# A change to a kernel

A Trainium2 kernel in raw Bass. Each change is traced through the code before it is run; then its result is given, and at the end why.

## The inputs

The reference program's inputs, by name, type and shape:

~~~text
x: float32 [4, 256, 256]
ctx_1024: float32 [4, 4096, 256]
L0_xattn_Wq: float32 [256, 256]
L0_xattn_bq: float32 [256]
L0_xattn_Wk: float32 [256, 256]
L0_xattn_bk: float32 [256]
L0_xattn_Wv: float32 [256, 256]
L0_xattn_bv: float32 [256]
L0_xattn_Wh: float32 [256, 256]
L0_xattn_bh: float32 [256]
L0_attn_Wqkv: float32 [256, 768]
L0_attn_bqkv: float32 [768]
L0_attn_Wout: float32 [256, 256]
L0_attn_bout: float32 [256]
L0_attn_omega: float32 [2, 16, 16, 32]
L0_attn_quad_nodes: float32 [2]
L0_attn_quad_weights: float32 [2]
L0_ffn_w_gate: int32 [768, 256]
L0_ffn_w_up: int32 [768, 256]
L0_ffn_w_down: int32 [256, 768]
~~~

## The kernel

This version passes the check below. Parts that the changes do not touch are left out, as marked.

~~~python
import concourse.bass as bass
from concourse import mybir
from contextlib import ExitStack
FP32 = mybir.dt.float32
FP32R = mybir.dt.float32r
BF16 = mybir.dt.bfloat16
INT32 = mybir.dt.int32
ALU = mybir.AluOpType
ACT = mybir.ActivationFunctionType
AX = mybir.AxisListType
B, S, D = 4, 256, 256
T = 4096
H = 16
DH = D // H
P = 128
CI = D // P
ST = S // P
CH = 512
NCH = T // CH
TT = CH // P
GH = 4
G = H // GH
STEPS = TT * G
PAIRS = TT // 2
QUAD = 2 * 2
M, R = 32, 2
F = R * M
HID = 768
HB = HID // P
EPS = 1e-5
ROOT_SEED, ROOT_STEPS = float(0x5F3759DF), 3
QUANT = 1.0 / 127.0
# ... lines 33 to 35 left out
HALF = H // CI
ROWS = P // 2
# ... lines 38 to 45 left out
DEN_LEAST, DEN_MOST = 2.0 ** -40, 2.0 ** 40
# ... lines 47 to 51 left out
SETUP_STEP = 5 * STEPS
UNITS = {0: ("k", 0, 0), 1: ("k", 0, 1), 4: ("k", 1, 0), 5: ("k", 1, 1),
         8: ("v", 0, 0), 10: ("v", 1, 0), 12: ("v", 2, 0), 13: ("v", 3, 0)}
VECTOR_ONLY = ("ln0", "kbd0", "kbd1", "qcopy", "qcopy0", "fullmax", "o", "ss0", "ss1", "norm0", "norm1",
               *(f"gate{k}" for k in range(HB)))
HEAD = ["ln0", "ln0T", "q", "kbd0", "max0", "max1", "kbd1", "max2", "max3", "maxT"]
# ... lines 58 to 74 stand in the diff
WIDE_QUADS = {AT[n] // QUAD for n in WIDE}
ACT_BEHIND = {n: 1 - AT[n] % 2 if AT[n] // QUAD in WIDE_QUADS else QUAD - 1 - AT[n] % QUAD for n in FEATS + GATES}
NEEDS = {"maxT": "max3", "oT0": "o", "oT1": "o", "qk1": "ln1T", "v": "ln1T", "qkT0": "norm0", "qkT1": "norm1",
         **{n: "qkT1" for n in FEATS}, **{f"A{p}": "qkT1" for p in range(H // 2)},
         **{f"pv{g}": f"A{2 * g + 1}" for g in range(G)}, "o2T0": "pv3", "o2T1": "pv3",
         **{f"gu{k}": f"gate{k - 2}" if k >= 2 else "ln2T" for k in range(HB)},
         **{f"max{n}": f"kbd{n // 2}" for n in range(4)}}
class Signals(dict):
# ... lines 83 to 93 left out
    def __init__(self, sem, prefix, head):
        for name in self.NAMES:
            self[name] = sem(prefix + name)
        self["k_stacked"] = [sem(prefix + "k_stacked0"), sem(prefix + "k_stacked1")]
# ... lines 98 to 103 left out
    def at(self, kind, clock, name):
        heads, tails, is_tail = clock
# ... lines 106 to 114 left out
    def ready(self, clock, name, banks):
        stages, products = self.stages["operand"][clock[2]], self.stages["product"][clock[2]]
        i, k = stages.index(name), products.index(name)
        need = NEEDS.get(name)
        i = stages.index(need) if need in stages else i - 1
        if k >= banks:
            i = max(i, stages.index(products[k - banks]))
        return self.at("operand", clock, stages[i])
class Interleaved(Signals):
    def __init__(self, sem, prefix):
        super().__init__(sem, prefix, HEAD)
# ... lines 126 to 132 stand in the diff
            self.rank[kind] = {s: i + 1 for i, s in enumerate(members)}
    def at(self, kind, clock, name):
        return self.rank[kind][(clock[1] if clock[2] else clock[0], name)]
    def ready(self, clock, name, banks):
        batch = clock[1] if clock[2] else clock[0]
        mine = TAIL if clock[2] else HEAD
        need = NEEDS.get(name) or mine[mine.index(name) - 1]
        least = self.rank["operand"][(batch, need)]
        products = [s for s in self.order if s in self.rank["product"]]
# ... lines 142 to 147 left out
BS = NCH * STEPS
STACKED = 16 * SLOTS
Q_STACKED = 16 * SLOTS
def stages_of(b, step):
    tails = [(b - 1, n) for n in TAIL if b and AT[n] == step]
    heads = [(b + 1, n) for n in HEAD if b + 1 < B and HEAD_AT[n] == step]
    return tails + heads
def perceiver(nc, x, ctxT, wqT, bq, wkT, bk, wvT, bv, whT, bh, wqkv, bqkv, wout, bout,
              omega, nodes, weights, wgT, wuT, wdT, out):
    ctx = ExitStack()
    with ctx:
        def sb(name, shape, dt=FP32):
            return ctx.enter_context(nc.sbuf_tensor(name, shape, dt))
        def sem(name):
            return ctx.enter_context(nc.semaphore(name))
# ... lines 163 to 166 left out
        oscr = scratch("oscr", [H, S, DH], FP32)
        wk = [sb("wk_hi", [P, CI, D], FP32R), sb("wk_lo", [P, CI, D], FP32R)]
        wv = [sb("wv_hi", [P, CI, D], FP32R), sb("wv_lo", [P, CI, D], FP32R)]
        wq_sb, wh_sb, wout_sb = sb("wq_sb", [P, CI, D]), sb("wh_sb", [P, CI, D]), sb("wout_sb", [P, CI, D])
        wqkv_sb = sb("wqkv_sb", [P, CI, 3 * D])
        wg_r, wu_r, wd_sb = sb("wg", [P, CI, HID], FP32R), sb("wu", [P, CI, HID], FP32R), sb("wd_sb", [P, HB, D])
        om_sb = sb("om_sb", [P, CI, P])
# ... lines 174 to 177 left out
        bh_sb, bout_sb = sb("bh_sb", [P, D]), sb("bout_sb", [P, D])
        bqkv_sb = sb("bqkv_sb", [P, 3 * D])
        node, weight = sb("node", [P, 1]), sb("weight", [P, 1])
        node_neg, clip_most, clip_least = sb("node_neg", [P, 1]), sb("clip_most", [P, 1]), sb("clip_least", [P, 1])
        node_amp = sb("node_amp", [P, R])
        feat_weight = sb("feat_weight", [P, 1])
        head_mask = sb("head_mask", [P, H // 2])
        half_power, root_power = sb("half_power", [P, ST]), sb("root_power", [P, R])
        ident = sb("ident", [P, P])
        ident_heads = sb("ident_heads", [P, DH, HALF])[:, :, :]
        causal = sb("causal", [P, 3 * P])
# ... lines 189 to 202 left out
        den_in = sb("den_in", [P, 2, H])
        den_ok = sb("den_ok", [P, 2])
        verdict, verdict_int = sb("verdict", [1, 1]), sb("verdict_int", [1, 1], INT32)
        xs, xn = sb("xs", [P, ST, D]), sb("xn", [P, ST, D])
        xh, xhT = sb("xh", [P, ST, D]), sb("xhT", [P, CI, S])
        xT = sb("xT", [P, CI, S])
        stats, mv = sb("stats", [P, ST, 6]), sb("mv", [P, ST, 2])
        veps, rstd = sb("veps", [P, ST]), sb("rstd", [P, ST])
        rden = sb("rden", [P, H])
        y = sb("y", [P, ST, D])
        chunk_max = y[:, 0, :].rearrange("p (t h c) -> p t h c", t=ST, c=NCH)
        qk = sb("qk", [P, ST, 2 * D])
        o_sb = qk[:, :, :].rearrange("p t (g s) -> p (t g) s", s=S)
        v1 = sb("v1", [P, ST, H, DH + 1])
        ss, rnorm = sb("ss", [P, ST, 2 * H]), sb("rnorm", [P, ST, 2 * H])
        qkT = sb("qkT", [P, 4, S])
        feat = sb("feat", [P, 2, 2, 2, S])
        kfeat = sb("kfeat", [P, 2, 2, S])
        amat = sb("amat", [P, GH, 3 * P])
# ... lines 222 to 226 left out
        hid = flat_amat.rearrange("p (k s) -> p k s", s=S)
        x_parts = [sb("x_hi", [P, CI, S], FP32R)[:, :, :], sb("x_lo", [P, CI, S], FP32R)[:, :, :]]
        gate_e, up = kfeat[:, 0, :, :], kfeat[:, 1, :, :]
        wstage = feat_flat
        wq_rows = kfeat_flat[:, 0:CI * D]
        ps_s = [ctx.enter_context(nc.psum_tensor(f"ps_s{i}", [P, 1024], FP32)) for i in range(2)]
        ps_o = ctx.enter_context(nc.psum_tensor("ps_o", [P, 1024], FP32))
        ps_pa = ctx.enter_context(nc.psum_tensor("ps_pa", [P, 1024], FP32))
        ps_p, ps_a = ps_pa[:, 0:512], ps_pa[:, 512:1024]
        wk_in, wq_in, wv_in, b_in, late_in, om_in, i_in, w_ready = (
            sem(n) for n in ("wk_in", "wq_in", "wv_in", "b_in", "late_in", "om_in", "i_in", "w_ready"))
        b_turned, bv_in, wq_turned = sem("b_turned"), sem("bv_in"), sem("wq_turned")
        setup_dve, setup_pool, setup_pow = sem("setup_dve"), sem("setup_pool"), sem("setup_pow")
        hot_made, hot_rows, hot_in = sem("hot_made"), sem("hot_rows"), sem("hot_in")
# ... lines 241 to 246 stand in the diff
            with eng.Fori(0, NCH // 2 - 1) as c:
                body(c * 2 + (p0 + 1), 1, c + p0 // 2, False, False)
                body(c * 2 + (p0 + 2), 0, c + (p0 // 2 + 1), False, False)
            body(p0 + NCH - 1, 1, p0 // 2 + NCH // 2 - 1, False, True)
        def bank_of(c, name, clock, alone):
            if not alone or name == "down":
                return ps_pa[:, :] if name in WIDE else ps_a
            if alone == "head":
# ... lines 255 to 266 left out
        def tail_of(b):
            return (b + 2, b, True)
# ... lines 269 to 279 left out
        def _(sp):
# ... lines 281 to 296 left out
            def write_key_half(c, q, par, j):
                wait_all((c["k_out"], q * 2 + (j + (2 if c is general else 1))))
                sp.dma_start(kscr[par][:, j, :, :].rearrange("i p t -> p i t"),
                             kparts[:, :, j, :].bitcast(FP32)).then_inc(c["k_written"], 16)
# ... lines 301 to 335 left out
            def write_output(c, clock):
                wait_all((c["operand"], c.at("operand", clock, "oT1")))
                for t in range(ST):
                    sp.dma_start(oscr[:, t * P:(t + 1) * P, :].rearrange("h s d -> s h d"),
                                 y[:, t, :].rearrange("p (h d) -> p h d", h=H)).then_inc(c["o_written"], 16)
            def regroup_output(c, tails):
                wait_all((c["o_written"], tails * 32 + 32))
                sp.dma_start(y[:, :, :], oscr.rearrange("(t a) (u s) d -> (a u) t (s d)", t=ST, u=S // DH)
                             ).then_inc(c["o_in"], 16)
            def store(c, clock, b):
                b = address(b)
                wait_all((c["operand"], c.at("operand", clock, "down")))
                sp.dma_start(out[bass.ds(b, 1), :, :].rearrange("b (i p) d -> p (b i) d", p=P),
                             y[:, :, :]).then_inc(c["stored"], 16)
            sp.dma_start(wstage[:, 0:CI * D].rearrange("p (i n) -> p i n", i=CI), wr(wkT)).then_inc(wk_in, 16)
            load_ctx(fast, NCH, 0)
            load_head(fast, 0)
            sp.dma_start(b_rows[:, 0:CI], bq).then_inc(b_in, 16)
            sp.dma_start(b_rows[:, CI:2 * CI], bk).then_inc(b_in, 16)
            sp.dma_start(wq_rows.rearrange("p (i n) -> p i n", i=CI), wr(wqT)).then_inc(wq_in, 16)
            sp.dma_start(wstage[:, CI * D:2 * CI * D].rearrange("p (i n) -> p i n", i=CI), wr(wvT)).then_inc(wv_in, 16)
# ... lines 357 to 360 left out
            sp.wait_ge(hot_rows, 1)
# ... lines 362 to 369 left out
            sp.wait_ge(hot_in, 16)
# ... lines 371 to 373 left out
            for b in range(B):
                for p in range(NCH):
# ... lines 376 to 378 left out
                    if p == 0 and b:
                        load_x(fast, b - 1,
                               *([(fast["operand"], fast.at("operand", tail_of(b - 2), "down"))] if b > 1 else []))
                        write_output(fast, tail_of(b - 1))
                        regroup_output(fast, b - 1)
                    if q + 3 < B * NCH:
# ... lines 385 to 406 stand in the diff
                c = general
                sp.sem_inc(c["stored"], 16)
                load_ctx(c, 2 * NCH, 0)
                load_ctx(c, 2 * NCH, 1)
                write_keys(c, 0, 0)
                stack_keys(c, 0, 0)
                with sp.Fori(0, B) as b:
                    load_head(c, b, (c["stored"], b * 16 + 16))
# ... lines 415 to 439 left out
                sp.wait_ge(c["stored"], B * 16 + 16)
                sp.wait_ge(c["k_stacked"][0], (B * NCH + 1) * STACKED)
# ... lines 442 to 444 left out
        def _(pe):
            mm = nc.tensor.matmul
            unit_out, wide_out = [None], [0]
            def project(c, unit, q, par, bank=ps_p):
                kind, j, part = unit
# ... lines 450 to 520 left out
            def stage(c, name, clock, alone):
# ... lines 522 to 568 left out
                elif kind == "feat":
                    for i in range(2):
                        for e in range(2):
                            at, pair = e * 512 + i * S, 2 * n + e
                            rows32 = slice(pair % 4 * 32, pair % 4 * 32 + 32)
                            last = mm(bank[:, at:at + S], om_sb[rows32, pair // 4, :], qkT[rows32, 2 * i + pair // 4, :],
                                      start=True, stop=True, skip_group_check=True)
                elif kind == "A":
                    f = n // 2
                    pe.wait_ge(c["kfeat"], c.at("kfeat", clock, f"feat{f}"))
                    for first, at in ((0, 0), (P, S)):
                        for e in range(2):
                            rows64 = slice(e * ROWS, (e + 1) * ROWS)
# ... lines 582 to 598 left out
                last.then_inc(c["product"], 1)
            def down_part(c, k, bank, clock=None):
                if clock is not None:
                    pe.wait_ge(c["operand"], c.at("operand", clock, f"gate{k}"))
                for t in range(ST):
                    last = mm(bank[:, t * D:(t + 1) * D], hid[:, k, t * P:(t + 1) * P], wd_sb[:, k, :],
                              start=k + t == 0, stop=k == HB - 1, skip_group_check=True)
                return last
            def warm(bank, count):
                for _ in range(count):
# ... lines 609 to 616 stand in the diff
                        stage(c, name, clock, alone)
            def value_product(c, n, s, par, starts, stops, vtile):
                i, g = s // G, s % G
                pe.wait_ge(c["exp_done"], n + (3 if c is general else 1))
                if c is general and g == 0:
                    pe.wait_ge(c["v_ready"], vtile + 2)
                elif c is fast and s % (STEPS // PAIRS) == 0:
# ... lines 624 to 630 left out
                last.then_inc(c["pv_done"], 1)
            def score(c, s, par, queries):
                i, g = s // G, s % G
                for j in (0, 2, 1, 3):
                    half, u = divmod(head_of_step(g, j), HALF)
                    rows = slice(half * ROWS, (half + 1) * ROWS)
# ... lines 637 to 639 left out
            def attend_pass(c, batch, q, n0, vt, stacked, par, first, last_chunk, next_values):
                pe.wait_ge(c["k_stacked"][par], stacked * STACKED + STACKED)
                for s in range(STEPS):
                    pe.wait_ge(c["exp_done"], n0 + (s + 1))
                    if first and s == 0:
                        pe.wait_ge(c["q_ready"], batch * G + G)
# ... lines 646 to 700 left out
            for b in range(B):
                for p in range(NCH):
# ... lines 703 to 712 left out
                    for s in range(0, STEPS, QUAD):
# ... lines 714 to 721 left out
                        else:
                            for t in (0, 1):
                                fast_scores(b, q, s + t)
                            values_up_to(n)
                            for t in (2, 3):
                                fast_scores(b, q, s + t)
# ... lines 728 to 738 stand in the diff
                c = general
                pe.sem_inc(c["pv_done"], NPROB)
                for unit in UNITS.values():
                    if unit[0] == "k":
                        project_free(c, unit, 0, 0)
                        project(c, unit, 0, 0)
                with pe.Fori(0, B) as b:
                    products(c, ["ln0T", "q"], head_general(b))
                    def maximum_pass(p, par, half, first, last_chunk):
# ... lines 748 to 751 left out
                        for s in range(STEPS):
                            t, hp = s // (H // 2), s % (H // 2)
                            pe.wait_ge(c["mreduced"], n0 + (s + 1))
                            for j in range(2):
                                h = 2 * hp + j
                                half, u = divmod(h, HALF)
                                rows = slice(half * ROWS, (half + 1) * ROWS)
# ... lines 759 to 774 left out
        def _(pool):
# ... lines 776 to 804 left out
            pool.dma_start(wqkv_sb[:, :, :], wr(wqkv)).then_inc(late_in, 16)
            for h in range(H):
                row, col = (h % 8) * DH, (h % 2) * F
                pool.dma_start(om_sb[row:row + DH, h // 8, col:col + F],
                             omega[h * DH:(h + 1) * DH, :]).then_inc(om_in, 16)
# ... lines 810 to 815 left out
            pool.dma_start(wd_sb[:, :, :].bitcast(INT32), wr(wdT)).then_inc(i_in, 16)
            def weighted(c, f, clock):
                pool.wait_ge(c["acted"], c.at("acted", clock, f"feat{f}"))
                pool.tensor_tensor(kfeat[:, f % 2, :, :], feat[:, f % 2, :, 1, :],
                                   feat_weight[:, :].unsqueeze(2).to_broadcast([P, 2, S]), ALU.mult
                                   ).then_inc(c["kfeat"], 1)
            def stage(c, name, clock):
                if name in FEATS:
                    weighted(c, FEATS.index(name), clock)
                elif name in ("ln0", "wh", "wout"):
                    power(c, name, clock)
            pool.wait_ge(setup_pow, 1)
            pool.tensor_tensor(node_amp[:, :], node_amp[:, :], root_power[:, :], ALU.pow).then_inc(setup_pow, 1)
            for b in range(B):
# ... lines 830 to 837 stand in the diff
                with pool.Fori(0, B) as b:
                    power(general, "ln0", head_general(b))
                    for name in TAIL:
                        stage(general, name, tail_general(b))
        @block.scalar
        def _(act):
            def probabilities(c, n, s):
                act.wait_ge(c["scores"], n + 1)
                act.wait_ge(c["pv_done"], n + 1)
                nc.scalar.activation(probs[s % NPROB][:, :], ps_s[s % 2][:, :], ACT.Exp,
                                     scale=float(DH) ** -0.5).then_inc(c["exp_done"], 1)
            def stage(c, name, clock, alone=False):
                if name in FEATS:
                    every = feat[:, FEATS.index(name) % 2, :, :, :].rearrange("p b c s -> p (b c s)")
                    act.wait_ge(c["operand"], c.at("operand", clock, name))
                    nc.scalar.activation(every, every, ACT.Exp, bias=node_neg[:, :]).then_inc(c["acted"], 1)
                else:
                    k = GATES.index(name)
                    act.wait_ge(c["product"], c.at("product", clock, name))
                    bank = bank_of(c, name, clock, alone)
                    nc.scalar.activation(gate_e[:, k % 2, :], bank[:, 0:S], ACT.Tanh, scale=QUANT / 2)
                    nc.scalar.activation(up[:, k % 2, :], bank[:, S:2 * S], ACT.Copy).then_inc(c["acted"], 1)
# ... lines 860 to 864 left out
            nc.scalar.activation(kstack[1][0:CI * SHIFT, :, :], one_hot[0:CI * SHIFT, :].unsqueeze(2)
                                 .to_broadcast([CI * SHIFT, HALF, CH]), ACT.Copy).then_inc(hot_rows, 1)
            act.wait_ge(wq_in, 16)
            nc.scalar.activation(by_heads(wq_sb), by_dims(wq_rows), ACT.Copy).then_inc(wq_turned, 1)
            for n in range(B * BS):
                act.wait_ge(fast["scores"], n + 1)
                if n >= AHEAD:
                    act.wait_ge(fast["pv_done"], n - AHEAD + 1)
                nc.scalar.activation(probs[n % AHEAD][:, :], ps_s[n % 2][:, :], ACT.Exp,
                                     scale=float(DH) ** -0.5).then_inc(fast["exp_done"], 1)
# ... lines 875 to 882 stand in the diff
                act.sem_inc(general["exp_done"], 2)
                with act.Fori(0, B) as b:
                    loop_of_steps(general, b)
                    for name in FEATS + GATES:
                        stage(general, name, tail_general(b), True)
        @block.vector
        def _(dve):
            v = nc.vector
            def cut(hi, lo, src):
                v.tensor_copy(hi, src)
                dve.drain()
                return v.tensor_tensor(lo, src, hi.bitcast(FP32), ALU.subtract)
            def split_ctx(c, q, par):
                dve.wait_ge(c["ctx_in"], q * 16 + 16)
                cut(ctx_hi[par][:, :, :], ctx_lo[par][:, :, :], ctx_raw[:, :, :]).then_inc(c["ctx_split"], 1)
            def keys_out(c, q, j, bank=ps_p):
# ... lines 899 to 901 left out
                bias = bk_sb[:, j:j + 1]
                v.tensor_scalar(kparts[:, 0, j, :], bank[:, :], bias, None, ALU.add)
                dve.drain()
                v.scalar_tensor_tensor(kparts[:, 1, j, :], bank[:, :], bias, kparts[:, 0, j, :].bitcast(FP32),
                                       ALU.add, ALU.subtract).then_inc(c["k_out"], 1)
            def values_out(c, vt, tile, par, steps_before):
                dve.wait_ge(c["v_proj"], vt + (tile + 1))
                if tile == 0 and steps_before is not None:
                    dve.wait_ge(c["pv_done"], steps_before + NPROB)
                v.tensor_tensor(values[par][:, tile, :, 0:DH],
                                ps_p[:, 0:D].rearrange("p (h d) -> p h d", h=H),
                                bv_sb[:, :].rearrange("p (h d) -> p h d", h=H), ALU.add).then_inc(c["v_ready"], 1)
            def fast_values_out(q, pair):
                dve.wait_ge(fast["v_proj"], q * PAIRS + pair + 1)
                if pair == 0 and q >= 2:
                    dve.wait_ge(fast["pv_done"], (q - 1) * STEPS)
# ... lines 918 to 934 left out
            def inverse_root(r, a, t):
                v.tensor_scalar(r.bitcast(INT32), a.bitcast(INT32), -0.5, ROOT_SEED, ALU.mult, ALU.add)
                for _ in range(ROOT_STEPS):
                    dve.drain()
                    v.scalar_tensor_tensor(t, a, -0.5, r, ALU.mult, ALU.mult)
                    dve.drain()
                    v.tensor_tensor(t, t, r, ALU.mult)
                    dve.drain()
                    last = v.scalar_tensor_tensor(r, t, 1.5, r, ALU.add, ALU.mult)
                return last
# ... lines 945 to 981 left out
                    v.tensor_tensor(xs[:, :, :], xs[:, :, :], (bh_sb if name == "wh" else bout_sb)[:, :].unsqueeze(1)
                                    .to_broadcast([P, ST, D]), ALU.add)
# ... lines 984 to 1134 left out
            def setup_tail():
# ... lines 1136 to 1142 left out
                dve.wait_ge(om_in, 16 * H)
# ... lines 1144 to 1151 left out
                dve.drain()
                dve.sem_inc(w_ready, 1)
            def fast_slot(b, p, s):
# ... lines 1155 to 1167 left out
                    keys_out(fast, q + 2, KEY_SLOTS[s], keys_bank(q + 2, KEY_SLOTS[s]))
                for name, clock in stages_at(b, p * STEPS + s):
                    stage(fast, name, clock)
                if s == SPLIT_SLOT and q + 3 < B * NCH:
                    split_ctx(fast, q + 3, 1 - p % 2)
            for b in range(B):
# ... lines 1174 to 1189 stand in the diff
                c = general
                v.memset(ps_o[:, :], 0.0)
                dve.drain()
                dve.sem_inc(c["k_out"], 1)
                dve.sem_inc(c["v_ready"], 1)
                dve.sem_inc(c["mreduced"], 2)
# ... lines 1196 to 1199 left out
                with dve.Fori(0, B) as b:
                    for name in ("ln0", "ln0T", "q", "qcopy0"):
                        stage(c, name, head_general(b))
                    def maximum_pass(p, par, half, first, last_chunk):
                        q, n0 = b * (2 * NCH) + p, b * BS + p * STEPS
                        for s in range(STEPS):
# ... lines 1206 to 1210 left out
                            if s in UNITS:
                                kind, j, part = UNITS[s]
# ... lines 1213 to 1218 left out
                    dve.drain()
# ... lines 1220 to 1256 left out
~~~

## The check

Each version is built for the chip and then run in the instruction-level simulator with its race detector on. The run must end, and the outputs must be finite and agree with the reference within bounds. A version can fail by a data race, a semaphore race, a deadlock, NaN or inf, wrong values, a read of memory that it has not written, or a refusal by the build. The simulator fills memory that was never written with NaN and refuses most reads of bytes that still belong to an earlier tile.

## Change 1, to the kernel above

~~~diff
--- before.py
+++ after.py
@@ -58,17 +58,25 @@
 HEAD_FIRST = ["ln0", "ln0T", "q", "kbd0", "kbd1", "max0", "max1", "max2", "max3", "maxT"]
 HEAD_GENERAL = ["ln0", "ln0T", "q", "qcopy0", "fullmax", "maxT", "qcopy"]
 AT = {"o": 1, "oT0": 3, "oT1": 4, "yT": 12, "wh": 13, "ln1T": 19, "qk0": 20, "ss0": 20, "qk1": 22, "ss1": 22, "v": 24,
-      "norm0": 26, "qkT0": 26, "norm1": 27, "qkT1": 28,
-      "feat0": 32, "feat1": 38, "A0": 42, "A1": 46, "feat2": 48, "pv0": 50, "A2": 54, "A3": 58, "pv1": 60, "feat3": 62,
-      "A4": 64, "A5": 70, "pv2": 72, "A6": 74, "A7": 78, "pv3": 80, "o2T0": 84, "o2T1": 86, "y2T": 88, "wout": 90,
-      "ln2T": 94, "gu0": 96, "gate0": 98, "gu1": 100, "gate1": 101, "gu2": 102, "gate2": 103, "gu3": 104, "gate3": 105,
-      "gu4": 106, "gate4": 107, "gu5": 110, "gate5": 111, "down": 122}
+      "norm0": 26, "norm1": 27, "qkT0": 28, "qkT1": 30,
+      "feat0": 38, "feat1": 42, "A0": 46, "A1": 48, "pv0": 52, "feat2": 54, "A2": 58, "A3": 62, "feat3": 64, "pv1": 66,
+      "A4": 70, "A5": 74, "pv2": 76, "A6": 78, "A7": 80, "pv3": 84, "o2T0": 86, "o2T1": 88, "y2T": 90, "wout": 92,
+      "ln2T": 96, "gu0": 99, "gate0": 101, "gu1": 102, "gate1": 103, "gu2": 104, "gate2": 105, "gu3": 106, "gate3": 107,
+      "gu4": 110, "gate4": 111, "gu5": 120, "gate5": 121, "down": 124}
 TAIL = list(AT)
-HEAD_AT = {"ln0": 86, "ln0T": 92, "q": 99, "kbd0": 106, "max0": 108, "kbd1": 110, "max1": 112, "max2": 115,
+HEAD_AT = {"ln0": 86, "ln0T": 94, "q": 100, "kbd0": 106, "max0": 108, "kbd1": 110, "max1": 112, "max2": 115,
            "max3": 116, "maxT": 118}
-WARM = {"yT": 30, "ln1T": 14, "qkT0": 22, "A0": 14, "y2T": 3, "ln2T": 12, "gu0": 3, "down": 5}
-WARM_JUDGED = 12
-NORMALISED = TAIL.index("oT1") + 1
+LAST_PRODUCTS = ["oT0", "oT1", "yT0", "yT1", "wh0", "wh1", "ln1T0", "ln1T1", "qk0", "qk1", "v", "qkT0", "qkT1",
+                 "feat0", "feat1", "A0", "A1", "feat2", "pv0", "A2", "A3", "feat3", "pv1", "A4", "A5", "pv2", "A6", "A7", "pv3",
+                 "o2T0", "o2T1", "y2T0", "y2T1", "wout0", "wout1", "ln2T", "gu0", "gu1", "gu2", "gu3", "gu4", "gu5",
+                 "down0", "down1"]
+LAST_VECTOR = ["o0", "y0", "y1", "yT0", "var1", "xn1_0", "xn1_1", "ln1T0", "qk0", "qk1", "norm0", "norm1", "qkT0",
+               "feat0", "feat1", "v", "A0", "A1", "feat2", "A2", "A3", "feat3", "A4", "A5", "A6", "A7", "o2T0", "o2T1", "y2T0",
+               "var2", "xn2_0", "xn2_1", "ln2T", *(f"{n}{k}" for k in range(HB) for n in ("gu", "gate")), "out0", "out1"]
+LAST_SCALAR = ["o1", "yT1", "ln1T1", "square0", "square1", "qkT1", "feat0", "feat1", "A0", "A1", "pv0", "feat2", "A2", "A3",
+               "pv1", "feat3", "A4", "A5", "pv2", "A6", "A7", "pv3", "y2T1", *(f"gu{k}" for k in range(HB))]
+LAST_POOL = ["var1", "feat0", "feat1", "feat2", "feat3", "var2"]
+LAST_BANKS = [n for g in range(G) for n in (f"A{2 * g}", f"A{2 * g + 1}", f"pv{g}")]
 FEATS = [f"feat{f}" for f in range(G)]
 WIDE = FEATS + [f"A{p}" for p in range(H // 2)]
 GATES = [f"gu{k}" for k in range(HB)]
@@ -126,7 +134,6 @@
         self.order = [(0, n) for n in HEAD_FIRST]
         for b in range(B):
             self.order += [(tail, n) for step in range(BS) for tail, n in stages_of(b, step)]
-        self.order += [(B - 1, n) for n in TAIL]
         self.rank = {}
         for kind, (per_head, per_tail) in self.stages.items():
             members = [s for s in self.order if s[1] in per_head or s[1] in per_tail]
@@ -241,6 +248,23 @@
         judged = sem("judged")
         fast = Interleaved(sem, "f_")
         general = Signals(sem, "g_", HEAD_GENERAL)
+        last_product, last_vector, last_scalar, last_pool, o_in_last = (
+            sem(n) for n in ("l_product", "l_vector", "l_scalar", "l_pool", "o_in_last"))
+        def product_of(name):
+            return last_product, LAST_PRODUCTS.index(name) + 1
+        def vector_of(name):
+            return last_vector, LAST_VECTOR.index(name) + 1
+        def scalar_of(name):
+            return last_scalar, LAST_SCALAR.index(name) + 1
+        def pool_of(name):
+            return last_pool, LAST_POOL.index(name) + 1
+        halves = [ps[:, k * 512:(k + 1) * 512] for ps in (ps_s[0], ps_s[1], ps_o) for k in range(2)]
+        def last_wide(name):
+            if name in FEATS:
+                return ps_s[FEATS.index(name) % 2]
+            return (ps_o, ps_pa)[LAST_BANKS.index(name) % 2]
+        def last_gate_bank(k):
+            return halves[(0, 1, 4, 5)[k % 4]]
         block = ctx.enter_context(nc.Block())
         def looped_passes(eng, body, p0=0):
             body(p0, 0, p0 // 2, True, False)
@@ -385,22 +409,30 @@
                         load_ctx(fast, NCH, q + 3)
                     if p == 1 and b + 1 < B:
                         load_head(fast, b + 1, (fast["product"], fast.at("product", head_of(b), "ln0T")))
-                    if q + 2 < B * NCH:
-                        write_key_half(fast, q + 2, p % 2, 0)
                     if b + 1 < B and p == HEAD_AT["q"] // STEPS:
                         write_queries(fast, head_of(b + 1))
                         stack_queries(fast, b + 1, qstacks[(b + 1) % 2])
                     if b + 1 < B and p == HEAD_AT["maxT"] // STEPS:
                         shift_queries(fast, head_of(b + 1), qstacks[(b + 1) % 2])
                     if q + 2 < B * NCH:
+                        write_key_half(fast, q + 2, p % 2, 0)
+                    if q + 2 < B * NCH:
                         write_key_half(fast, q + 2, p % 2, 1)
                     if b and p == AT["down"] // STEPS:
                         store(fast, tail_of(b - 1), b - 1)
             load_x(fast, B - 1, (fast["operand"], fast.at("operand", tail_of(B - 2), "down")))
-            write_output(fast, tail_of(B - 1))
-            regroup_output(fast, B - 1)
-            store(fast, tail_of(B - 1), B - 1)
-            sp.wait_ge(fast["stored"], B * 16)
+            for t in range(ST):
+                sp.wait_ge(*vector_of(f"y{t}"))
+                sp.dma_start(oscr[:, t * P:(t + 1) * P, :].rearrange("h s d -> s h d"),
+                             y[:, t, :].rearrange("p (h d) -> p h d", h=H)).then_inc(fast["o_written"], 16)
+            sp.wait_ge(fast["o_written"], B * 32)
+            for t, landed in enumerate((fast["o_in"], o_in_last)):
+                sp.dma_start(y[:, t, :], oscr[t * HALF:(t + 1) * HALF, :, :].rearrange("a (u s) d -> (a u) (s d)", u=S // DH)
+                             ).then_inc(landed, 16)
+            for t in range(ST):
+                sp.wait_ge(*vector_of(f"out{t}"))
+                sp.dma_start(out[B - 1, t * P:(t + 1) * P, :], y[:, t, :]).then_inc(fast["stored"], 16)
+            sp.wait_ge(fast["stored"], (B + 1) * 16)
             sp.sem_inc(fast["landed"], 1)
             sp.wait_ge(judged, 3)
             with sp.If(sp.value_load(verdict_int[0:1, 0:1]) < 1):
@@ -609,8 +641,6 @@
                     mm(bank[:, 0:P], ident[:, :], ident[:, :], start=True, stop=True)
             def products(c, names, clock, alone=False):
                 for name in names:
-                    if alone and c is fast:
-                        warm(ps_p, WARM.get(name, 0))
                     if alone and name[:4] == "gate" and name != "gate0":
                         down_part(c, int(name[4:]) - 1, ps_a, clock)
                     if name not in VECTOR_ONLY:
@@ -728,11 +758,142 @@
                             for t in range(QUAD):
                                 fast_slot(b, p, s + t)
             values_up_to(B * BS)
-            products(fast, TAIL[:NORMALISED], tail_of(B - 1), True)
-            warm(ps_p, WARM_JUDGED)
+            def turn_rows(bank, t, rows):
+                for i in range(CI):
+                    last = nc.tensor.transpose(bank[:, i * P:(i + 1) * P], rows[:, t, i * P:(i + 1) * P], ident[:, :])
+                return last
+            def rows_by(bank, t, w, n, col=0):
+                for k in range(CI):
+                    last = mm(bank[:, 0:n], xT[:, k, t * P:(t + 1) * P], w[:, k, col:col + n], start=k == 0, stop=k == CI - 1)
+                return last
+            def last_features(f):
+                bank = last_wide(f"feat{f}")
+                for i in range(2):
+                    for e in range(2):
+                        at, pair = e * 512 + i * S, 2 * f + e
+                        rows32 = slice(pair % 4 * 32, pair % 4 * 32 + 32)
+                        last = mm(bank[:, at:at + S], om_sb[rows32, pair // 4, :], qkT[rows32, 2 * i + pair // 4, :],
+                                  start=True, stop=True, skip_group_check=True)
+                last.then_inc(last_product, 1)
+            def last_pairs(n):
+                f, bank = n // 2, last_wide(f"A{n}")
+                for first, at in ((0, 0), (P, S)):
+                    for e in range(2):
+                        rows64 = slice(e * ROWS, (e + 1) * ROWS)
+                        last = mm(bank[:, e * 512 + at:e * 512 + at + S - first], kfeat[rows64, f % 2, n % 2, first:first + P],
+                                  feat[rows64, f % 2, n % 2, 0, first:S], start=True, stop=True, skip_group_check=True)
+                last.then_inc(last_product, 1)
+            def last_values(g):
+                pe.wait_ge(*vector_of(f"A{2 * g + 1}"))
+                pe.wait_ge(*scalar_of(f"A{2 * g + 1}"))
+                bank = last_wide(f"pv{g}")
+                for j in range(GH):
+                    mm(bank[32 * j:32 * j + DH + 1, 0:S], v1[:, 0, g * GH + j, :], amat[:, j, 0:S],
+                       start=True, stop=False, skip_group_check=True)
+                    last = mm(bank[32 * j:32 * j + DH + 1, P:S], v1[:, 1, g * GH + j, :], amat[:, j, S:S + P],
+                              start=False, stop=True, skip_group_check=True)
+                last.then_inc(last_product, 1)
+            def last_gates(k):
+                if k >= 4:
+                    pe.wait_ge(*vector_of(f"gu{k - 4}"))
+                bank = last_gate_bank(k)
+                for i, w in enumerate((wg_r, wu_r)):
+                    for n in range(CI):
+                        for part in range(2):
+                            last = mm(bank[:, i * S:(i + 1) * S], w[:, n, k * P:(k + 1) * P],
+                                      x_parts[part][:, n, :], start=n + part == 0, stop=n + part == CI)
+                last.then_inc(last_product, 1)
+            def last_down(k):
+                pe.wait_ge(*vector_of(f"gate{k}"))
+                for t in range(ST):
+                    last = mm((ps_p, ps_a)[t][:, 0:D], hid[:, k, t * P:(t + 1) * P], wd_sb[:, k, :],
+                              start=k == 0, stop=k == HB - 1)
+                    if k == HB - 1:
+                        last.then_inc(last_product, 1)
+            for t in range(ST):
+                pe.wait_ge(*vector_of("o0"))
+                for g in range(G):
+                    if g == G // 2:
+                        pe.wait_ge(*scalar_of("o1"))
+                    last = nc.tensor.transpose(halves[t][:, g * P:(g + 1) * P], o_sb[:, g, t * P:(t + 1) * P], ident[:, :])
+                last.then_inc(last_product, 1)
+            warm(ps_p, 12)
             pe.wait_ge(judged, 1)
             nc.tensor.transpose(ps_a[0:1, 0:P], den_ok[:, 0:1], ident[:, :]).then_inc(judged, 1)
-            products(fast, TAIL[NORMALISED:], tail_of(B - 1), True)
+            warm(ps_p, 26)
+            pe.wait_ge(fast["o_in"], B * 16)
+            turn_rows(halves[2], 0, y).then_inc(last_product, 1)
+            pe.wait_ge(o_in_last, 16)
+            turn_rows(halves[3], 1, y).then_inc(last_product, 1)
+            for t in range(ST):
+                pe.wait_ge(*(scalar_of("yT1") if t else vector_of("yT0")))
+                rows_by(halves[4 + t], t, wh_sb, D).then_inc(last_product, 1)
+            warm(ps_p, 7)
+            for t in range(ST):
+                pe.wait_ge(*vector_of(f"xn1_{t}"))
+                turn_rows(halves[2 + t], t, xn).then_inc(last_product, 1)
+            for t in range(ST):
+                pe.wait_ge(*(scalar_of("ln1T1") if t else vector_of("ln1T0")))
+                rows_by(halves[t], t, wqkv_sb, 2 * D).then_inc(last_product, 1)
+            for t in range(ST):
+                last = rows_by(ps_p[:, t * D:(t + 1) * D], t, wqkv_sb, D, 2 * D)
+            last.then_inc(last_product, 1)
+            warm(ps_o, 14)
+            for t in range(ST):
+                pe.wait_ge(*vector_of(f"norm{t}"))
+                for i in range(4):
+                    last = nc.tensor.transpose(halves[2 + t][:, i * P:(i + 1) * P], qk[:, t, i * P:(i + 1) * P], ident[:, :])
+                last.then_inc(last_product, 1)
+            pe.wait_ge(*vector_of("qkT0"))
+            pe.wait_ge(*scalar_of("qkT1"))
+            for f in range(2):
+                last_features(f)
+            warm(ps_o, 10)
+            pe.wait_ge(*vector_of("v"))
+            for g in range(G):
+                pe.wait_ge(*pool_of(f"feat{g}"))
+                if g:
+                    pe.wait_ge(*vector_of(f"A{2 * g - 2 + (g % 2)}"))
+                    pe.wait_ge(*scalar_of(f"A{2 * g - 2 + (g % 2)}"))
+                last_pairs(2 * g)
+                if g:
+                    pe.wait_ge(*scalar_of(f"pv{g - 1}"))
+                last_pairs(2 * g + 1)
+                if g + 2 < G:
+                    pe.wait_ge(*vector_of(f"feat{g}"))
+                    last_features(g + 2)
+                if g == G - 1:
+                    for t in range(ST):
+                        for k in range(G - 1):
+                            nc.tensor.transpose(halves[t][:, k * P:(k + 1) * P], o_sb[:, k, t * P:(t + 1) * P], ident[:, :])
+                last_values(g)
+            pe.wait_ge(*scalar_of(f"pv{G - 1}"))
+            for t in range(ST):
+                k = G - 1
+                nc.tensor.transpose(halves[t][:, k * P:(k + 1) * P], o_sb[:, k, t * P:(t + 1) * P], ident[:, :]
+                                    ).then_inc(last_product, 1)
+            warm(ps_p, 3)
+            for t in range(ST):
+                pe.wait_ge(*vector_of(f"o2T{t}"))
+                turn_rows(halves[2 + t], t, y).then_inc(last_product, 1)
+            for t in range(ST):
+                pe.wait_ge(*(scalar_of("y2T1") if t else vector_of("y2T0")))
+                rows_by(halves[4 + t], t, wout_sb, D).then_inc(last_product, 1)
+            warm(ps_p, 7)
+            for t in range(ST):
+                pe.wait_ge(*vector_of(f"xn2_{t}"))
+                for i in range(CI):
+                    last = nc.tensor.transpose(halves[2][:, i * S + t * P:i * S + (t + 1) * P], xn[:, t, i * P:(i + 1) * P],
+                                               ident[:, :])
+            last.then_inc(last_product, 1)
+            warm(ps_p, 4)
+            pe.wait_ge(*vector_of("ln2T"))
+            for k in range(HB):
+                last_gates(k)
+                if k >= 2:
+                    last_down(k - 2)
+            for k in (HB - 2, HB - 1):
+                last_down(k)
             pe.wait_ge(judged, 3)
             with pe.If(pe.value_load(verdict_int[0:1, 0:1]) < 1):
                 pe.wait_ge(fast["landed"], 1)
@@ -830,8 +991,16 @@
                 for step in range(BS):
                     for name, clock in stages_at(b, step):
                         stage(fast, name, clock)
-            for name in TAIL:
-                stage(fast, name, tail_of(B - 1))
+            def last_power(name):
+                pool.wait_ge(*vector_of(name))
+                pool.tensor_tensor(rstd[:, :], veps[:, :], half_power[:, :], ALU.pow).then_inc(last_pool, 1)
+            last_power("var1")
+            for f in range(G):
+                pool.wait_ge(*scalar_of(f"feat{f}"))
+                pool.tensor_tensor(kfeat[:, f % 2, :, :], feat[:, f % 2, :, 1, :],
+                                   feat_weight[:, :].unsqueeze(2).to_broadcast([P, 2, S]), ALU.mult
+                                   ).then_inc(last_pool, 1)
+            last_power("var2")
             pool.wait_ge(judged, 3)
             with pool.If(pool.value_load(verdict_int[0:1, 0:1]) < 1):
                 pool.wait_ge(fast["landed"], 1)
@@ -875,8 +1044,49 @@
                 for name in FEATS + GATES:
                     if n >= BS and AT[name] + ACT_BEHIND[name] == n % BS:
                         stage(fast, name, tail_of(n // BS - 1))
-            for name in FEATS + GATES:
-                stage(fast, name, tail_of(B - 1), True)
+            def last_columns(name, product, bank):
+                act.wait_ge(*product_of(product))
+                nc.scalar.activation(xT[:, :, P:S], bank[:, 0:S].rearrange("p (i s) -> p i s", i=CI), ACT.Copy
+                                     ).then_inc(last_scalar, 1)
+            def last_corner(n):
+                act.wait_ge(*vector_of(f"A{n}"))
+                bank = last_wide(f"A{n}")
+                nc.scalar.activation(amat[:, n % 2 * 2:n % 2 * 2 + 2, P:S],
+                                     bank[:, :].rearrange("p (e k) -> p e k", e=2)[:, :, P:S], ACT.Copy
+                                     ).then_inc(last_scalar, 1)
+            def last_exponential(f):
+                every = feat[:, f % 2, :, :, :].rearrange("p b c s -> p (b c s)")
+                act.wait_ge(*vector_of(f"feat{f}"))
+                nc.scalar.activation(every, every, ACT.Exp, bias=node_neg[:, :]).then_inc(last_scalar, 1)
+            act.wait_ge(fast["pv_done"], B * BS)
+            nc.scalar.activation(o_sb[:, G // 2:G, :], ps_o[:, 512:1024].rearrange("p (g s) -> p g s", s=S), ACT.Copy
+                                 ).then_inc(last_scalar, 1)
+            last_columns("yT1", "yT1", halves[3])
+            last_columns("ln1T1", "ln1T1", halves[3])
+            for t in range(ST):
+                act.wait_ge(*vector_of(f"qk{t}"))
+                nc.scalar.activation(feat[:, 0, t, :, :].rearrange("p c s -> p (c s)"), qk[:, t, :], ACT.Square
+                                     ).then_inc(last_scalar, 1)
+            act.wait_ge(*product_of("qkT1"))
+            nc.scalar.activation(qkT[:, :, P:S], halves[3].rearrange("p (i s) -> p i s", i=4), ACT.Copy
+                                 ).then_inc(last_scalar, 1)
+            for f in range(2):
+                last_exponential(f)
+            for g in range(G):
+                for n in (2 * g, 2 * g + 1):
+                    last_corner(n)
+                act.wait_ge(*product_of(f"pv{g}"))
+                nc.scalar.activation(o_sb[:, g, :], last_wide(f"pv{g}")[:, 0:S], ACT.Copy).then_inc(last_scalar, 1)
+                if g + 2 < G:
+                    last_exponential(g + 2)
+            last_columns("y2T1", "y2T1", halves[3])
+            for k in range(HB):
+                act.wait_ge(*product_of(f"gu{k}"))
+                if k >= 2:
+                    act.wait_ge(*vector_of(f"gate{k - 2}"))
+                bank = last_gate_bank(k)
+                nc.scalar.activation(gate_e[:, k % 2, :], bank[:, 0:S], ACT.Tanh, scale=QUANT / 2)
+                nc.scalar.activation(up[:, k % 2, :], bank[:, S:2 * S], ACT.Copy).then_inc(last_scalar, 1)
             act.wait_ge(judged, 3)
             with act.If(act.value_load(verdict_int[0:1, 0:1]) < 1):
                 act.wait_ge(fast["landed"], 1)
@@ -1174,16 +1384,134 @@
                 for p in range(NCH):
                     for s in range(STEPS):
                         fast_slot(b, p, s)
-            for name in TAIL[:NORMALISED]:
-                stage(fast, name, tail_of(B - 1), True)
-            dve.drain()
+            def heads_of(t):
+                return halves[t].rearrange("p (h c) -> p h c", c=32)
+            def last_checks(t):
+                heads = heads_of(t)
+                v.tensor_scalar(den_in[:, 0, :], heads[:, :, DH], DEN_LEAST, DEN_MOST, ALU.max, ALU.min)
+                dve.drain()
+                v.tensor_tensor(den_in[:, 1, :], den_in[:, 0, :], heads[:, :, DH], ALU.is_equal)
+                dve.drain()
+                v.tensor_reduce(den_ok[:, 1:2], den_in[:, 1, :], AX.X, ALU.min)
+                dve.drain()
+                v.tensor_tensor(den_ok[:, 0:1], den_ok[:, 0:1], den_ok[:, 1:2], ALU.min)
+                dve.drain()
+            def last_columns(product, bank):
+                dve.wait_ge(*product_of(product))
+                v.tensor_copy(xT[:, :, 0:P], bank[:, 0:S].rearrange("p (i s) -> p i s", i=CI)).then_inc(last_vector, 1)
+            def add_bias(bias):
+                v.tensor_tensor(xs[:, :, :], xs[:, :, :], bias[:, :].unsqueeze(1).to_broadcast([P, ST, D]), ALU.add)
+                dve.drain()
+            def last_norm(product, var):
+                for t in range(ST):
+                    dve.wait_ge(*product_of(f"{product}{t}"))
+                    v.tensor_tensor(xs[:, t, :], xs[:, t, :], halves[4 + t][:, 0:D], ALU.add)
+                    dve.drain()
+                    v.bn_stats(stats[:, t, :], xs[:, t, :])
+                dve.drain()
+                for t in range(ST):
+                    v.bn_aggr(mv[:, t, :], stats[:, t, :])
+                dve.drain()
+                v.tensor_scalar(veps[:, :], mv[:, :, 1], EPS, None, ALU.add).then_inc(last_vector, 1)
+                dve.wait_ge(*pool_of(var))
+                for t in range(ST):
+                    v.tensor_scalar(xn[:, t, :], xs[:, t, :], mv[:, t, 0:1], rstd[:, t:t + 1], ALU.subtract, ALU.mult
+                                    ).then_inc(last_vector, 1)
+            def last_clip(f):
+                dve.wait_ge(*product_of(f"feat{f}"))
+                v.tensor_scalar(feat[:, f % 2, :, :, :].rearrange("p b c s -> p (b c s)"), last_wide(f"feat{f}")[:, :],
+                                clip_most[:, :], clip_least[:, :], ALU.min, ALU.max).then_inc(last_vector, 1)
+            def last_masks(n):
+                dve.wait_ge(*product_of(f"A{n}"))
+                blocks = last_wide(f"A{n}")[:, :].rearrange("p (e b k) -> p e b k", e=2, k=P)
+                into = amat[:, n % 2 * 2:n % 2 * 2 + 2, :].rearrange("p e (b k) -> p e b k", k=P)
+                v.tensor_tensor(into[:, :, 0:3:2, :], blocks[:, :, 0:3:2, :],
+                                causal[:, 0:P].unsqueeze(1).unsqueeze(1).to_broadcast([P, 2, 2, P]), ALU.mult
+                                ).then_inc(last_vector, 1)
+            dve.wait_ge(fast["pv_done"], B * BS)
+            v.tensor_copy(o_sb[:, 0:G // 2, :], ps_o[:, 0:512].rearrange("p (g s) -> p g s", s=S)).then_inc(last_vector, 1)
+            dve.wait_ge(fast["stored"], (B - 1) * 16)
+            for t in range(ST):
+                dve.wait_ge(*product_of(f"oT{t}"))
+                v.reciprocal(rden[:, :], heads_of(t)[:, :, DH])
+                dve.drain()
+                by_half = halves[t].rearrange("p (g a e c) -> p a g e c", a=CI, e=CI, c=32)
+                scale = rden[:, :].rearrange("p (g a e) -> p a g e", a=CI, e=CI)
+                for a in range(CI):
+                    last = v.tensor_tensor(y[:, t, a * P:(a + 1) * P].rearrange("p (g e d) -> p g e d", e=CI, d=DH),
+                                           by_half[:, a, :, :, 0:DH],
+                                           scale[:, a, :, :].unsqueeze(3).to_broadcast([P, G, CI, DH]), ALU.mult)
+                last.then_inc(last_vector, 1)
+                dve.drain()
+            for t in range(ST):
+                last_checks(t)
             dve.sem_inc(judged, 1)
+            dve.wait_ge(fast["x_in"], B * 16)
+            add_bias(bh_sb)
             dve.wait_ge(judged, 2)
             v.tensor_reduce(verdict[:, :], ps_a[0:1, 0:P], AX.X, ALU.min)
             dve.drain()
             v.tensor_copy(verdict_int[:, :], verdict[:, :]).then_inc(judged, 1)
-            for name in TAIL[NORMALISED:]:
-                stage(fast, name, tail_of(B - 1), True)
+            last_columns("yT0", halves[2])
+            last_norm("wh", "var1")
+            last_columns("ln1T0", halves[2])
+            for t in range(ST):
+                dve.wait_ge(*product_of(f"qk{t}"))
+                v.tensor_tensor(qk[:, t, :], halves[t], bqkv_sb[:, 0:2 * D], ALU.add).then_inc(last_vector, 1)
+                if t == 0:
+                    add_bias(bout_sb)
+            for t in range(ST):
+                dve.wait_ge(*scalar_of(f"square{t}"))
+                v.tensor_reduce(ss[:, t, :], feat[:, 0, t, :, :].rearrange("p c s -> p (c s)").rearrange("p (h d) -> p h d", d=DH),
+                                AX.X, ALU.add)
+            every, roots = (a[:, :, :].rearrange("p t h -> p (t h)") for a in (ss, rnorm))
+            dve.drain()
+            v.tensor_scalar(every, every, 1e-24, None, ALU.max)
+            dve.drain()
+            inverse_root(roots, every, feat[:, 1, 0, 0, 0:ST * 2 * H])
+            dve.drain()
+            for t in range(ST):
+                qk3 = qk[:, t, :].rearrange("p (h d) -> p h d", d=DH)
+                v.tensor_tensor(qk3, qk3, rnorm[:, t, :].unsqueeze(2).to_broadcast([P, 2 * H, DH]), ALU.mult
+                                ).then_inc(last_vector, 1)
+            dve.wait_ge(*product_of("qkT0"))
+            v.tensor_copy(qkT[:, :, 0:P], halves[2].rearrange("p (i s) -> p i s", i=4)).then_inc(last_vector, 1)
+            for f in range(2):
+                last_clip(f)
+            dve.wait_ge(*product_of("v"))
+            v.tensor_tensor(v1[:, :, :, 0:DH], ps_p[:, :].rearrange("p (t h d) -> p t h d", t=ST, d=DH),
+                            bqkv_sb[:, 2 * D:3 * D].rearrange("p (h d) -> p h d", h=H).unsqueeze(1).to_broadcast([P, ST, H, DH]),
+                            ALU.add).then_inc(last_vector, 1)
+            for g in range(G):
+                for n in (2 * g, 2 * g + 1):
+                    last_masks(n)
+                if g + 2 < G:
+                    dve.wait_ge(*product_of(f"A{2 * g + 1}"))
+                    last_clip(g + 2)
+            for t in range(ST):
+                heads = heads_of(t)
+                dve.wait_ge(*product_of(f"o2T{t}"))
+                v.tensor_scalar(rden[:, :], heads[:, :, DH], 1e-6, None, ALU.max)
+                dve.drain()
+                v.reciprocal(rden[:, :], rden[:, :])
+                dve.drain()
+                v.tensor_tensor(y[:, t, :].rearrange("p (h d) -> p h d", d=DH), heads[:, :, 0:DH],
+                                rden[:, :].unsqueeze(2).to_broadcast([P, H, DH]), ALU.mult).then_inc(last_vector, 1)
+                dve.drain()
+            last_columns("y2T0", halves[2])
+            last_norm("wout", "var2")
+            dve.wait_ge(*product_of("ln2T"))
+            cut(x_parts[0], x_parts[1], halves[2].rearrange("p (i s) -> p i s", i=CI)).then_inc(last_vector, 1)
+            for k in range(HB):
+                dve.wait_ge(*scalar_of(f"gu{k}"))
+                v.tensor_tensor(hid[:, k, :], up[:, k % 2, :], last_gate_bank(k)[:, 0:S], ALU.mult).then_inc(last_vector, 1)
+                dve.drain()
+                v.scalar_tensor_tensor(hid[:, k, :], gate_e[:, k % 2, :], 1.0, hid[:, k, :], ALU.add, ALU.mult
+                                       ).then_inc(last_vector, 1)
+            for t in range(ST):
+                dve.wait_ge(*product_of(f"down{t}"))
+                v.scalar_tensor_tensor(y[:, t, :], (ps_p, ps_a)[t][:, 0:D], QUANT ** 3 / 2, xs[:, t, :], ALU.mult, ALU.add
+                                       ).then_inc(last_vector, 1)
             dve.wait_ge(judged, 3)
             with dve.If(dve.value_load(verdict_int[0:1, 0:1]) < 1):
                 dve.wait_ge(fast["landed"], 1)
~~~

### Trace

1. Hunks in order.
   - `AT`/`HEAD_AT` are respaced and `TAIL` reordered. `LAST_*` name lists replace `WARM`.
   - `self.order` loses the last tail.
   - Five new semaphores, `halves` (six PSUM banks: ps_s0 0/1, ps_s1 2/3, ps_o 4/5), `last_wide` and `last_gate_bank` are added.
   - SP: key half 0 is written after the query work; the last output goes out in per-t DMAs.
   - PE, Pool, ACT and DVE: hand-written last tail instead of `stage(...)` over `TAIL`.

2. Do the counters match emission order?
   - DVE emits o0, y0, y1, yT0, var1, xn1_0, xn1_1, ln1T0, qk0, qk1, norm0, norm1, qkT0, feat0, feat1, v. The loop gives A0 A1 feat2, A2 A3 feat3, A4 A5, A6 A7. Then o2T0, o2T1, y2T0, var2, xn2_0/1, ln2T, (gu, gate) x6, out0, out1. This equals `LAST_VECTOR`.
   - PE emits in g=0 A0, A1, feat2, pv0; g=1 A2, A3, feat3, pv1; g=2 A4, A5, pv2; g=3 A6, A7, pv3. The early o2T transposes carry no increment. Six gu follow, and down increments only at k=5, twice. This equals `LAST_PRODUCTS`.
   - ACT emits o1, yT1, ln1T1, square0/1, qkT1, feat0/1, A0, A1, pv0, feat2, A2, A3, pv1, feat3 and so on, equal to `LAST_SCALAR`. Pool's six also match. Each new compute counter has one incrementing engine.

3. DMA counts.
   - `o_written`: three earlier batches give 96, two more DMAs 128, and `B * 32` is 128.
   - `o_in`: 48 + 16 = 64 = `B * 16`; the t=1 transfer has its own `o_in_last`. PE reads y[:,0] while y[:,1] lands, which is disjoint.
   - `stored`: 48 + 2*16 = 80 = `(B + 1) * 16`. DVE's wait for 48 precedes its y writes.
   - The regroup slice `oscr[t*8:(t+1)*8]` as (a u)(s d) is 8*16 = 128 by 256, the same map as the old "(t a)" form.
   - oscr is rewritten only after y0. That follows stored=48, hence the earlier regroup.

4. Opening: are ps_o, ps_s and o_sb free? DVE reads ps_o bank 0 and ACT bank 1, both after `pv_done` B*BS. The Trainium skill allows two engines on different banks. PE waits for o0, then for o1 at g=2, and writes halves[0]/[1]. ACT had finished exps there, since value products wait on `exp_done`. The o_sb alias qk was last read by earlier PE or DVE work, ordered through PE's chain. The layout (g a e c) with 4*2*2*32 = 512 and y column a*128+g*32+e*16+d agrees with two halves of eight heads, provided the hidden `head_of_step` has j//2 as half; the score order (0,2,1,3) fits that.

5. First LN. wh goes to halves[4]/[5], whose readers o0/o1 were waited for. `last_norm` drains after each xs add, after `bn_stats` and after `bn_aggr`; Pool's rstd is waited for. xT half 0 is DVE's and half 1 ACT's, and `rows_by(t)` reads only its own half after that engine's wait. ln1T0 overwrites xT only after product wh1. Does adding `bout_sb` early change anything? xn1 was already computed from xs, and `last_norm("wout")` no longer adds a bias, so it is added once.

6. qk and norms. ACT squares qk[:, t] (512) into feat[:,0,t] (2*256 = 512). DVE waits for square{t} before reducing, and normalises in place only after both. inverse_root's scratch is feat[:,1,0,0,0:64], matching the 64 sums; drains sit between steps and before rnorm is read. v goes to ps_p in two closed groups; the second start clears bits but not data, by the Trainium skill's PSUM page, so t=0 columns stand.

7. The wide rotation, by index parity: A0 ps_o, A1 ps_pa, pv0 ps_o, A2 ps_pa, A3 ps_o, pv1 ps_pa, A4 ps_o, A5 ps_pa, pv2 ps_o, A6 ps_pa, A7 ps_o, pv3 ps_pa.
   - g=0: A1 overwrites v's bank, closed by `pe.wait_ge(*vector_of("v"))`. pv0 over A0 is closed by vector and scalar A1.
   - g=1: A2 over A1, waits name A1. A3 over pv0, wait scalar pv0.
   - g=2: A4 lands on A3's tensor, although the printed wait names A2. Is that short? `last_values(1)` already waited for A3 on both engines, and PE is in order, so it holds.
   - g=3: A6 over A5, waits A5; A7 over pv2, wait pv2.
   - ACT reads a bank's corner only after `vector_of(A{n})`, so DVE and ACT never share it.

8. Buffers behind that. amat slots 0,1 are rewritten by A2's mask after product A2, which follows pv0. Masks cover blocks 0 and 2, ACT covers block 1. feat2's clip follows product A1, and feat3's follows A3, so feat and kfeat are free, Pool's read included. Early o2T transposes use ps_s[0], whose feat2 was consumed before A4; slot 2 of o_sb is covered by scalar pv2. Rows 17-31 of each pv quadrant hold finite A data, and the transposed columns beyond DH are not read.

9. Deadlock walk, g=0: PE A0, A1, feat2; DVE masks A0, A1, clips feat2; ACT corners, waits pv0; PE pv0 needs only A1 on both; ACT copies, then exps feat2; Pool weights it. At g=1 PE needs Pool feat1, given long before. g=3 needs feat3, whose exp follows pv1. No cycle.

10. Gates use banks 0,1,4,5. k=4 and 5 wait for gu0, gu1, after both ACT and DVE reads. gate_e/up reuse waits for gate{k-2}. hid occupies amat (6*256 = 4*384 = 1536), whose last PE read precedes gu0. down t=0/1 sit in separate banks ps_p/ps_a with start at k=0, so no bits are cleared across groups. The moving fp32r operands come from `cut` into x_parts. Each VectorE instruction has at most one PSUM input.

11. Respaced normal tail. Wide residues mod 16 were 0,6,10,14 and stay 0,6,10,14 (38,42,46,48,54,58,62,64,70,74,78,80), so unit slots meet the same pattern. feat0's exp sits at step 39, A0 at 46. feat3 at 64 follows A3 at 62.
   - Question: q at 100 now lies between gu0 at 99 and gate0 at 101; is the bank overwritten too early? gu1 needs only ln2T and the previous product's operand, so the gu operand frees the bank and gate works from SBUF. The fast stage body is left out, but `NEEDS` supports this.
   - `keys_bank` is left out too; its dependence on wide quads cannot be seen.

12. SP reorder: half 0 now waits behind query writes in passes 6 and 7. Half 1 already stood behind them, and query work depends on keys for q+2 in no printed line. With the last tail removed from `self.order`, no printed lookup of `tail_of(B - 1)` as the final tail remains.

13. Weighing: counts, banks, drains and aliases all close. The riskiest new access is A4's write to ps_o over A3, closed by `pe.wait_ge(*vector_of(f"A{2 * g + 1}"))` and its scalar twin in `last_values(1)`. The remaining doubt is in hidden bank helpers under the new `AT`. The forecast is that it passes.

Verdict before the run: it passes the check (chance of passing: 82 in 100).

### Result

The version passed the check.

## Why change 1 passed

A near version failed with a data race:

~~~text
PsumBankConflict: PSUM bank conflict (core 0): Activation READ(ps_o) and the earlier DVE READ(ps_o) both use PSUM bank 4, partitions 0-31, and nothing orders them: the earlier instruction is DVE instruction #654 and engine Activation is only synchronized with DVE instructions through #652.
Prior Instruction I-14408 : DVE TensorCopy wait:S[f_pv_done]>=512 out=[dt.float32@qk_set:[[1024, 128], [256, 4], [1, 128]]] in=[dt.float32@ps_o_set:[[1024, 128], [256, 4], [1, 128]]]  update:S[l_vector]++1
[cut]
~~~

From that version to this one (the hunks that bear on the fault; 2 others are left out):

~~~diff
--- before.py
+++ after.py
@@ -807,11 +807,13 @@
                 pe.wait_ge(*vector_of(f"gate{k}"))
                 for t in range(ST):
-                    last = mm(ps_a[:, t * D:(t + 1) * D], hid[:, k, t * P:(t + 1) * P], wd_sb[:, k, :],
-                              start=k + t == 0, stop=k == HB - 1, skip_group_check=True)
+                    last = mm((ps_p, ps_a)[t][:, 0:D], hid[:, k, t * P:(t + 1) * P], wd_sb[:, k, :],
+                              start=k == 0, stop=k == HB - 1)
                     if k == HB - 1:
                         last.then_inc(last_product, 1)
             for t in range(ST):
-                pe.wait_ge(*(scalar_of("o1") if t else vector_of("o0")))
+                pe.wait_ge(*vector_of("o0"))
                 for g in range(G):
+                    if g == G // 2:
+                        pe.wait_ge(*scalar_of("o1"))
                     last = nc.tensor.transpose(halves[t][:, g * P:(g + 1) * P], o_sb[:, g, t * P:(t + 1) * P], ident[:, :])
                 last.then_inc(last_product, 1)
@@ -1058,5 +1060,5 @@
                 nc.scalar.activation(every, every, ACT.Exp, bias=node_neg[:, :]).then_inc(last_scalar, 1)
             act.wait_ge(fast["pv_done"], B * BS)
-            nc.scalar.activation(o_sb[:, :, P:S], ps_o[:, :].rearrange("p (g s) -> p g s", g=G)[:, :, P:S], ACT.Copy
+            nc.scalar.activation(o_sb[:, G // 2:G, :], ps_o[:, 512:1024].rearrange("p (g s) -> p g s", s=S), ACT.Copy
                                  ).then_inc(last_scalar, 1)
             last_columns("yT1", "yT1", halves[3])
@@ -1428,5 +1430,5 @@
                                 ).then_inc(last_vector, 1)
             dve.wait_ge(fast["pv_done"], B * BS)
-            v.tensor_copy(o_sb[:, :, 0:P], ps_o[:, :].rearrange("p (g s) -> p g s", g=G)[:, :, 0:P]).then_inc(last_vector, 1)
+            v.tensor_copy(o_sb[:, 0:G // 2, :], ps_o[:, 0:512].rearrange("p (g s) -> p g s", s=S)).then_inc(last_vector, 1)
             dve.wait_ge(fast["stored"], (B - 1) * 16)
             for t in range(ST):
~~~

The easiest place to break was the first read of `ps_o`. DVE and ACT both start it on `fast["pv_done"]` reaching `B * BS` = 512, and neither waits for the other. They are safe only by touching different banks: DVE reads `ps_o[:, 0:512]` and ACT reads `ps_o[:, 512:1024]`, each exactly one 2 KiB bank.

The near version split each 256-column group instead. DVE took `[:, :, 0:P]` of all four groups and ACT took `[:, :, P:S]`. Groups 0 and 1 lie in the first bank and groups 2 and 3 in the second, so both engines read both banks. The message names this pair: an Activation READ of `ps_o` against DVE TensorCopy with pattern `[256, 4], [1, 128]`, in bank 4. The columns were disjoint and both accesses were reads.

The rule is in the message and in the Trainium skill's PSUM page: two engines on one bank and quadrant need an order, reads included. The page reports that such a pair raises the error on trn2.

The split by bank changes what PE needs. Every transpose set now reads both engines' groups, so PE waits for `vector_of("o0")` and, at `g == G // 2`, for `scalar_of("o1")`.

The trace in hindsight. The forecast was right. Step 4 decided it: it set the DVE read on one bank and the ACT read on the other, and found PE's wait for o1 at g=2. Step 7 closed another DVE/ACT pairing through `act.wait_ge(*vector_of(f"A{n}"))`. The recounts agree: 128, 64 and 80 for the DMA semaphores, the bank rotation, 1536 for `hid`, and the residues 0, 6, 10, 14.

Step 4 assumed the left-out `head_of_step`, and step 11 left `keys_bank` and the fast stage body open. The pass settles these for the checked run. It settles nothing about the chip.

To carry over. When a PSUM tensor's evacuation is divided between DVE and ACT without an order between them, map each engine's columns to 512-column fp32 banks; disjoint columns are not enough, even for two reads. Then check that each consumer that reads both engines' shares waits for both.
